# A change to a kernel

A Trainium2 kernel in raw Bass. Each change is traced through the code before it is run; then its result is given, and at the end why.

## The inputs

From the reference program:

~~~python
kernel_name = 'mk_gnn_resnorm_d1_gnn_r8_07de26'
~~~

The reference program's inputs, by name, type and shape:

~~~text
x: float32 [12500, 64]
src: int32 [400000]
dst: int32 [400000]
L0_gnn_w_lin: float32 [64, 64]
L0_gnn_b_lin: float32 [64]
L0_gnn_enc_in_w: float32 [64, 192]
L0_gnn_enc_in_b: float32 [192]
L0_gnn_enc_out_w: float32 [64, 64]
L0_gnn_enc_out_b: float32 [64]
L0_gnn_enc_ff_w: float32 [64, 64]
L0_gnn_enc_ff_b: float32 [64]
L0_gnn_pma_lin_w: float32 [64, 64]
L0_gnn_pma_lin_b: float32 [64]
L0_gnn_pma_seed: float32 [1, 64]
L0_gnn_pma_in_w: float32 [64, 192]
L0_gnn_pma_in_b: float32 [192]
L0_gnn_pma_out_w: float32 [64, 64]
L0_gnn_pma_out_b: float32 [64]
L0_gnn_pma_ff_w: float32 [64, 64]
L0_gnn_pma_ff_b: float32 [64]
L0_gnn_dec_in_w: float32 [64, 192]
L0_gnn_dec_in_b: float32 [192]
L0_gnn_dec_out_w: float32 [64, 64]
L0_gnn_dec_out_b: float32 [64]
L0_gnn_dec_ff_w: float32 [64, 64]
L0_gnn_dec_ff_b: float32 [64]
~~~

## The kernel

This version passes the check below. Parts that the changes do not touch are left out, as marked.

~~~python
from contextlib import ExitStack
import concourse.bass as bass
from concourse import mybir
ALU = mybir.AluOpType
ACT = mybir.ActivationFunctionType
F32 = mybir.dt.float32
I32 = mybir.dt.int32
BF16 = mybir.dt.bfloat16
AX_X = mybir.AxisListType.X
P = 128
D = 64
DEG = 32
QUADS = P // DEG
OCT = 8
PAIRS = OCT // 2
OCTS_PER_IT = P // (QUADS * OCT)
RING = 8
MASKED = -3.0e38
FLT_MAX = 3.4028234663852886e38
EPS = 1e-5
SAMPLES = 1250
SAMPLE_TILES = 10
ROW = 3 * D
CHUNK = 4
STAGED = 16
DIRECT = 4
DIRECT_BUFFER = (0, 1, 0, 2)
PERIOD = 16
L_SCORES = 1
L_SOFTMAX = 2
L_NORM = 3
L_ATTEND = 4
L_H2 = 4
L_FF = 4
L_PMA = 4
L_BACK = 5
L_MASK2 = 8
L_SEED = 8
L_SEED_T = 9
L_WEIGHTS = 10
L_POOL = 11
L_DEC1 = 12
L_DEC2 = 13
L_OUT = 14
L_Y = 15
AT_SEARCH = -6
AT_STRETCH = -8
AT_ROWS = -16
class Step:
    def __init__(self, group, at, octets):
        self.group, self.at, self.looped, self.octets = group, at, not isinstance(group, int), octets
    def octet(self, lag):
        n = self.group * PERIOD + (self.at - lag)
        return n if self.looped else min(n, self.octets)
    def batch(self, lag):
        return self.group * (PERIOD // 2) + (self.at - lag) // 2
    def iteration(self, lag):
        return self.group * (PERIOD // 4) + (self.at - lag) // 4
    def round(self, lag):
        return self.group * (PERIOD // RING) + (self.at - lag) // RING
    def slot(self, lag, n):
        return (self.at - lag) % n
    def has(self, lag):
        return self.looped or 0 <= self.at - lag < self.octets
    def has_batch(self, lag):
        return (self.at - lag) % 2 == 0 and (self.looped or 0 <= self.at - lag < self.octets)
    def has_even(self, lag):
        return self.has_iteration(lag) and (self.at - lag) // 4 % 2 == 0
    def has_odd(self, lag):
        return self.has_iteration(lag) and (self.at - lag) // 4 % 2 == 1
    def has_iteration(self, lag):
        return (self.at - lag) % 4 == 0 and (self.looped or 0 <= self.at - lag < self.octets)
def wait(eng, sem, count):
    if isinstance(count, int) and count <= 0:
        return
    eng.wait_ge(sem, count)
def wait_apart(eng, sem, count, passed):
    if isinstance(count, int) and count <= 0:
        return
    eng.wait_ge(sem, count)
    if not isinstance(count, int):
        eng.sem_inc(passed, 1)
def gnn_kernel(nc, a, out):
    x, src, dst = a["x"], a["src"], a["dst"]
    w = {k[len("L0_gnn_"):]: v for k, v in a.items() if k.startswith("L0_gnn_")}
    N, E = x.shape[0], src.shape[0]
    ITS = -(-N // P)
    NPAD = ITS * P
    LAST = N - (ITS - 1) * P
    FULL = ITS - 1
    CHUNKS = -(-ITS // CHUNK)
    OCTETS = -(-N // (QUADS * OCT))
    STRIDE = E // SAMPLES
    WIN = STRIDE + DEG
    assert x.shape[1] == D and SAMPLES * STRIDE == E and STRIDE % DEG == 0 and WIN < 512 and ITS % 2 == 0
    SAMPLE_ROWS = SAMPLES // SAMPLE_TILES
    assert (SAMPLES - 1) // 16 * 16 == SAMPLES - 2 and ITS - (CHUNKS - 1) * CHUNK == 2 and CHUNKS > STAGED
    assert STAGED * CHUNK * ROW == RING * OCT * ROW
    BITS = 9
    def tiles_of(octet):
        if not isinstance(octet, int):
            return OCT
        return min(max(-(-N // QUADS) - octet * OCT, 0), OCT)
    LOOP_FROM = L_Y + 1
    GROUPS = (OCTETS - LOOP_FROM) // PERIOD - 1
    LOOP_TO = LOOP_FROM + PERIOD * GROUPS
    END = OCTETS + L_Y
    EARLY = (LOOP_TO - 1 - L_Y) // OCTS_PER_IT + 1
    NORM_PARTS = 7
    PARTS = [(EARLY * i // NORM_PARTS, EARLY * (i + 1) // NORM_PARTS) for i in range(NORM_PARTS)] + [(EARLY, ITS)]
    assert LOOP_TO + 1 + 2 * NORM_PARTS < END
    with ExitStack() as ctx:
        def sb(name, shape, dt=F32):
            return ctx.enter_context(nc.sbuf_tensor(name, shape, dt))
        def sem(name):
            return ctx.enter_context(nc.semaphore(name))
        win_table = nc.dram_tensor("win_table", (SAMPLES, 2 * WIN), I32).ap()
        table = nc.dram_tensor("node_table", (N, ROW), F32).ap()
# ... lines 119 to 122 left out
        h2 = sb("h2", [P, 2, 512])
        xb = sb("xb", [P, 2, 512])
# ... lines 125 to 129 left out
        top = sb("top", [P, 16])
# ... lines 131 to 133 left out
        count_turned = sb("count_turned", [P, DEG])
# ... lines 135 to 157 left out
        quad_of = sb("quad_of", [P, QUADS])
# ... lines 159 to 178 left out
        COLS = ["b_lin", "ff_b", "pma_b", "seed", "bq2", "bk2", "bv2", "bo2", "bff2", "bv3", "bo3", "bff3",
                "qs", "b1", "b3", "c2", "bv1", "bo1", "bq1", "q_b"]
        col = {n: i for i, n in enumerate(COLS)}
        def c_(n, rows_=D):
            return cols[0:rows_, col[n]:col[n] + 1]
# ... lines 184 to 191 left out
        win_idx = sb("win_idx", [P, 2], I32)
        win_first = sb("win_first", [P, DIRECT])
        win_elem = sb("win_elem", [P, DIRECT], I32)
        windows = sb("windows", [P, 3, 2 * WIN + DEG], I32)
        odd_row = sb("odd_row", [P, 1])
        odd_idx = sb("odd_idx", [P, 1], I32)
        odd_turned = sb("odd_turned", [P, 2, DEG], I32)
        below = sb("below", [P, 1])
        below_i = sb("below_i", [P, 1], I32)
        upto = sb("upto", [P, 1])
        below_bits = sb("below_bits", [P, BITS], I32)
        bit_of = sb("bit_of", [P, BITS], I32)
        count = sb("count", [P, 2, 1])
        count_quad = sb("count_quad", [P, 2, QUADS])
        staged = gathered[:, :, :].rearrange("p s n -> p (s n)").rearrange("p (c n) -> p c n", c=STAGED)
        turned = qT[:, 0:2, 0:2 * P]
        ps = ctx.enter_context(nc.psum_tensor("ps", [P, 8, 512], F32))
        B_Q, B_HX, B_S, B_AV, B_FF, B_POOL, B_SEED = 0, 1, 2, 4, 5, 6, 7
        ps_scores = ps[:, B_S:B_S + 2, :].rearrange("p h n -> p (h n)").rearrange("p (h n) -> p h n", h=2)[:, :, 0:256]
        ps_slots = ps_scores.rearrange("p h (t j) -> p h t j", j=DEG)
        ps_iota = ps[:, B_S, 256:256 + DEG]
        ps_seed = ps[:, B_SEED, 0:P]
        ps_seedT = ps[:, B_POOL, P:2 * P]
        ps_fin = ps[:, B_POOL, 2 * P:3 * P]
        psf = ps[:, :, :].rearrange("p b n -> p (b n)")
        ps_samples = psf[:, 5 * 512:5 * 512 + SAMPLES]
# ... lines 218 to 252 left out
        bits_ok = sem("bits_ok")
        shifted = sem("shifted")
        count_ok = sem("count_ok")
# ... lines 256 to 265 left out
        ff_ps = sem("ff_ps")
        xb_sb = sem("xb_sb")
        pma_ps = sem("pma_ps")
# ... lines 269 to 273 left out
        s_sb = sem("s_sb")
        s_top = sem("s_top")
        s_diff = sem("s_diff")
# ... lines 277 to 312 left out
        def steps(eng, body):
            for t in range(LOOP_FROM):
                body(Step(0, t, OCTETS))
            with eng.Fori(0, GROUPS) as group:
                for k in range(PERIOD):
                    body(Step(group, LOOP_FROM + k, OCTETS))
            for t in range(LOOP_TO, END + 1):
                body(Step(0, t, OCTETS))
        WEIGHT_LOADS = []
        def vec(name, lo=0, hi=D):
            return w[name][lo:hi].rearrange("(n o) -> n o", o=1)
        def load(dst_ap, src_ap):
            WEIGHT_LOADS.append((dst_ap, src_ap))
        FIRST_LOADS = [(wlin[0:D, :], w["w_lin"]), (wraw, w["enc_in_w"]), (mats["enc_out"][:, :], w["enc_out_w"]),
# ... lines 327 to 352 left out
        DIAG_LOADS = [(ff_diag[0:D, 0:D], w["enc_ff_w"]), (ff_diag[D:P, D:P], w["enc_ff_w"]),
                      (pma_diag[0:D, 0:D], w["pma_lin_w"]), (pma_diag[D:P, D:P], w["pma_lin_w"])]
        ALL_WEIGHTS = 16 * (len(WEIGHT_LOADS) + len(DIAG_LOADS))
        POOL_CONSTS = 4
        X_PARTS = [(0, 12), (12, 32), (32, 52), (52, 76), (76, FULL)]
        def part_of(m):
            return sum(1 for lo, _ in X_PARTS if lo <= m) - 1 if m < FULL else len(X_PARTS)
        def by_partition(t):
            return t[0:FULL * P].rearrange("(p m) d -> p m d", m=FULL)
        @block.sync
        def _(sp):
# ... lines 364 to 386 left out
            for c, edges in enumerate((dst, src)):
# ... lines 388 to 390 left out
                sp.dma_start(win_table[whole:SAMPLES, c * WIN:(c + 1) * WIN],
                             bass.AP(tensor=edges.tensor, offset=whole * STRIDE, ap=[[E - WIN - whole * STRIDE, 2], [1, WIN]])
                             ).then_inc(table_in, 16)
            def odd_rows(b, count):
                wait_apart(sp, odd_turned_ready, count, sp_passed)
                for q in range(QUADS):
                    _, at = nc.values_load_multi_w_load_instructions(
                        odd_turned[DEG * q:DEG * q + 1, b, :], engines=(mybir.EngineType.SP,), min_val=0,
                        max_val=SAMPLES - 1, skip_runtime_bounds_check_because="a count of the samples, less one")
                    for j in range(DEG):
                        sp.dma_start(windows[DEG * q + j:DEG * q + j + 1, 1 + b, 0:2 * WIN],
                                     win_table[bass.ds(at[j], 1), :]).then_inc(odd_in[b][q], 16)
            sp.wait_ge(table_in, 64)
            with sp.Fori(0, (ITS - 6) // 4) as pair:
# ... lines 405 to 408 left out
            for part, (lo, end) in enumerate(PARTS):
                sp.wait_ge(normed, part + 1)
                hi = min(end, ITS - 1)
                sp.dma_start(by_partition(out)[:, lo:hi, :], rows[:, lo:hi, :]).then_inc(out_done, 16)
# ... lines 413 to 418 left out
        def _(pool):
# ... lines 420 to 423 left out
            pool.wait_ge(pool_zero, 1)
            def one_where_zero(view, pattern, base, mult=1):
                nc.gpsimd.affine_select(out=view, in_=view, compare_op=ALU.not_equal, fill=1.0, base=base,
                                        pattern=pattern, channel_multiplier=mult).then_inc(pool_cst, 1)
            one_where_zero(ident[:, :], [[-1, P]], 0)
            def gather_windows(even, at):
                wait_apart(pool, win_idx_ready, even - 1, pool_passed)
                pool.indirect_dma_start(
                    out=windows[:, 0, 0:2 * WIN], out_offset=None, in_=win_table,
                    in_offset=bass.IndirectOffsetOnAxis(ap=win_idx[:, at:at + 1], axis=0)).then_inc(win_in[0], 16)
            def gather_direct(u):
                pool.wait_ge(win_elem_ready, u + 1)
                for c, edges in enumerate((dst, src)):
                    pool.indirect_dma_start(
                        out=windows[:, DIRECT_BUFFER[u], c * WIN:(c + 1) * WIN], out_offset=None,
                        in_=edges.rearrange("(n o) -> n o", o=1),
                        in_offset=bass.IndirectOffsetOnAxis(ap=win_elem[:, u:u + 1], axis=0)).then_inc(win_in[DIRECT_BUFFER[u]], 16)
            for u in range(2):
                gather_direct(u)
            for i in range(len(tab_out)):
                stored = 2 if i == len(tab_out) - 1 else 8
                pool.wait_ge(tab_out[i], 16 * stored)
            def step(s):
                if not s.has(0):
                    return
                if not s.looped and s.at in (0, 4):
                    u = 2 + s.at // 4
                    pool.wait_ge(idx_ready, u - 1)
                    gather_direct(u)
                if s.has_even(AT_STRETCH) and (s.looped or s.at >= 8):
                    wait_apart(pool, idx_ready, s.iteration(AT_STRETCH) - 1, pool_passed)
                    if not s.looped and s.at == 8:
                        pool.wait_ge(table_in, 64)
                    gather_windows(s.round(AT_STRETCH), s.slot(AT_STRETCH, PERIOD) // RING)
                wait_apart(pool, av_ps, s.octet(RING - 1), pool_passed)
                if s.has_iteration(0):
                    wait_apart(pool, idx_ready, s.iteration(0) + 1, pool_passed)
                first = s.slot(0, PERIOD) * OCT
                for t in range(tiles_of(s.octet(0))):
                    pool.indirect_dma_start(
                        out=gathered[:, s.slot(0, RING), t * ROW:(t + 1) * ROW], out_offset=None, in_=table,
                        in_offset=bass.IndirectOffsetOnAxis(
                            ap=idx[:, first // DEG, first % DEG + t:first % DEG + t + 1], axis=0),
                    ).then_inc(g_in[s.slot(0, RING)], 16)
            steps(pool, step)
        @block.tensor
        def _(pe):
# ... lines 471 to 478 left out
            def both(t):
                return t.rearrange("p a b -> p (a b)")
# ... lines 481 to 489 left out
            def turn_x(c):
                last = min((c + 1) * CHUNK, ITS)
                for i in sorted({part_of(m) for m in range(c * CHUNK, last)}):
                    pe.wait_ge(x_in[i], 16)
                wait(pe, x_copied, c - 1)
                for k in range((last - c * CHUNK) // 2):
                    m = c * CHUNK + 2 * k
                    mm = pe.transpose(ps[:, c % 2, k * P:(k + 1) * P],
                                      rows[:, m:m + 2, :].rearrange("p m d -> p (m d)"), ident[:, :])
                mm.then_inc(x_turned, 1)
# ... lines 500 to 538 left out
            def turn(s, c, bank):
                for p in range(PAIRS):
                    lo = 2 * p * ROW + c
                    mm = pe.transpose(ps[:, bank, p * P:(p + 1) * P],
                                      gathered[:, s.slot(0, RING), lo:lo + 2 * ROW - 2:3], ident[:, :])
                return mm
            def step(s):
# ... lines 546 to 564 left out
                if s.has_iteration(L_WEIGHTS):
                    wait(pe, p2_norm, s.iteration(L_WEIGHTS) + 1)
                    pe.transpose(ps_seedT, scores2[:, :], ident[:, :]).then_inc(seedT_ps, 1)
                if s.has(L_BACK):
                    if s.has(1):
                        wait(pe, h_sb, s.octet(0))
                    else:
                        wait(pe, back_sb, s.octet(L_BACK))
                    wait(pe, xp_sb, s.octet(L_BACK - 1))
                    for p in range(PAIRS):
                        mm = pe.transpose(ps[:, B_HX, p * P:(p + 1) * P],
# ... lines 576 to 578 left out
                    if c == 0:
                        wait(pe, s2_sb, s.iteration(L_BACK))
                    for p in range(PAIRS):
                        mm = pe.matmul(ps_seed[DEG * c:DEG * c + DEG, :], seed_u[:, 6 - 2 * p:38 - 2 * p],
# ... lines 583 to 585 left out
                if s.has(L_FF):
                    wait(pe, xp_sb, s.octet(L_FF))
                    wait(pe, h2_sb, s.octet(L_FF - 1))
                    pe.matmul(ps[:, B_FF, :], ff_diag[:, :], h2[:, s.slot(L_FF, 2), :], start=True, stop=True
                              ).then_inc(ff_ps, 1)
                if s.has_iteration(L_POOL):
                    wait(pe, weights2_ok, s.iteration(L_POOL) + 1)
                    wait(pe, y_ok, s.iteration(L_POOL))
                    wait(pe, back_sb, s.octet(L_POOL - OCTS_PER_IT))
                    for c in range(OCTS_PER_IT):
                        mm = pe.matmul(ps[DEG * c:DEG * c + DEG, B_POOL, :],
# ... lines 597 to 603 left out
                if s.has_iteration(L_OUT):
                    if s.has_iteration(L_WEIGHTS):
                        wait(pe, weights2_ok, s.iteration(L_WEIGHTS) + 1)
                    fin_op(s, L_OUT, decr_ok, ps_fin[:, 0:D], decr, ident)
                if s.has(0):
                    wait(pe, q_sb, s.octet(0))
                    landed = tiles_of(s.octet(0))
                    if landed:
                        pe.wait_ge(g_in[s.slot(0, RING)], s.round(0) * (16 * OCT) + 16 * landed)
                    turn(s, 0, B_Q).then_inc(q_ps, 1)
                    if s.has(L_BACK):
                        wait(pe, back_sb, s.octet(L_BACK - 1))
                    else:
                        wait(pe, h_sb, s.octet(0))
                    turn(s, 1, B_HX).then_inc(h_ps, 1)
                if s.has(L_PMA):
                    wait(pe, xb_sb, s.octet(L_PMA - 1))
                    pe.matmul(ps[:, B_FF, :], pma_diag[:, :], xb[:, s.slot(L_PMA, 2), :], start=True, stop=True
                              ).then_inc(pma_ps, 1)
                if s.has_batch(L_SCORES):
                    wait(pe, p_norm, s.batch(L_SCORES))
                    wait(pe, q_sb, s.octet(L_SCORES - 2))
                    wait_apart(pe, h_sb, s.octet(L_SCORES - 2), pe_passed)
                    if s.has_iteration(L_SCORES):
                        m = s.iteration(L_SCORES)
                        wait_apart(pe, count_ok, m + 1, pe_passed)
                        par = s.slot(L_SCORES, RING) // OCTS_PER_IT
                        pe.matmul(ps_counts[:, 0:QUADS], fold, count_quad[:, par, :], start=True, stop=True)
                        pe.matmul(ps_counts[:, QUADS:QUADS + 1], pool_perm, count[:, par, :], start=True, stop=True)
                    for par in range(2):
                        for p in range(PAIRS):
                            for q in range(QUADS):
                                for h in range(2):
                                    lo = p * P + DEG * q
                                    hi = D * h
                                    mm = pe.matmul(
                                        ps[DEG * q:DEG * q + DEG, B_S + h,
                                           (PAIRS * par + p) * DEG:(PAIRS * par + p + 1) * DEG],
                                        qT[hi:hi + D, s.slot(L_SCORES - par, 4), lo:lo + DEG],
# ... lines 643 to 645 left out
            def fin_op(s, lag, ready, out_, lhs, rhs):
                wait_apart(pe, ready, s.iteration(lag) + 1, pe_passed)
                if rhs is ident:
                    mm = pe.transpose(out_, lhs[:, :], rhs[0:lhs.shape[0], 0:lhs.shape[0]])
                else:
                    mm = pe.matmul(out_, lhs[:, :], rhs[:, :], start=True, stop=True)
                mm.then_inc(fin_ps, 1)
            steps(pe, step)
        @block.scalar
        def _(act):
            def copy(o, i):
                return nc.scalar.activation(o, i, ACT.Copy)
            for d_, s_ in FIRST_LOADS:
                act.dma_start(d_, s_).then_inc(w_first, 16)
            def turned_x(c):
                width = P * (min((c + 1) * CHUNK, ITS) - c * CHUNK) // 2
                act.wait_ge(x_turned, c + 1)
                wait(act, tab_ps, c - 1)
                copy(turned[:, c % 2, 0:width], ps[:, c % 2, 0:width]).then_inc(x_copied, 1)
# ... lines 665 to 674 left out
            def step(s):
                if s.has_iteration(L_DEC2):
                    wait(act, fin_ps, s.iteration(L_DEC2) * 6 + 2)
                    nc.scalar.activation(hid1[:, :], ps_fin[0:D, :], ACT.Identity, bias=c_("b1")).then_inc(hid1_ok, 1)
                if s.has_iteration(L_OUT):
                    wait(act, fin_ps, s.iteration(L_OUT) * 6 + 4)
                    nc.scalar.activation(hid2[:, :], ps_fin[0:D, :], ACT.Identity, bias=c_("b3")).then_inc(hid2_ok, 1)
                if s.has_iteration(L_SEED_T):
                    wait(act, s2_diff, s.iteration(L_SEED_T) + 1)
                    nc.scalar.activation(scores2[:, :], scores2[:, :], ACT.Exp).then_inc(p2_exp, 1)
                if s.has_iteration(L_DEC1):
                    wait(act, fin_ps, s.iteration(L_DEC1) * 6 + 1)
                    copy(pooledT[:, :], ps_fin[0:D, :]).then_inc(pooledT_ok, 1)
                if s.has(L_BACK):
                    act.wait_ge(back_ps, s.octet(L_BACK - 1))
                    wait(act, pool_ps, s.iteration(L_BACK) - 1)
                    copy(xp_rows[:, s.slot(L_BACK, RING), :], ps[:, B_HX, :]).then_inc(back_sb, 1)
                if s.has_batch(L_SOFTMAX):
                    wait(act, s_diff, s.batch(L_SOFTMAX) + 1)
                    nc.scalar.activation(ps_scores, ps_scores, ACT.Exp).then_inc(p_exp, 1)
                if s.has(0):
                    act.wait_ge(q_ps, s.octet(-1))
                    wait(act, s_ps, s.batch(4) + 1)
                    nc.scalar.activation(qT[:, s.slot(0, 4), :], ps[:, B_Q, :], ACT.Identity, bias=c_("q_b", P)
                                         ).then_inc(q_sb, 1)
                    act.wait_ge(h_ps, s.octet(-1))
                    wait(act, h2_sb, s.octet(RING - 1))
                    copy(hT[:, s.slot(0, RING), :], ps[:, B_HX, :]).then_inc(h_sb, 1)
                if s.has(L_PMA):
                    act.wait_ge(pma_ps, s.octet(L_PMA - 1))
                    wait(act, seed_ps, s.octet(L_PMA + 1))
                    nc.scalar.activation(xp[:, s.slot(L_PMA, 2), :], ps[:, B_FF, :], ACT.Relu,
                                         bias=c_("pma_b", P)).then_inc(xp_sb, 1)
                if not s.looped and s.at == LOOP_TO + 2:
                    deviation(0, EARLY, 1)
            def deviation(lo, hi, n):
                act.wait_ge(ln_ok, 5 * n)
                nc.scalar.activation(lnv[:, 3, lo:hi], lnv[:, 2, lo:hi], ACT.Sqrt, bias=eps[:, 0:1], scale=1.0
                                     ).then_inc(ln_std, 1)
# ... lines 714 to 716 left out
        def _(dve):
            V = nc.vector
            chained = [0]
            def link(ins):
                chained[0] += 1
                ins.then_inc(dve_chain, 1)
                dve.wait_ge(dve_chain, chained[0])
# ... lines 724 to 750 left out
            def weights_done(ins, n):
                ins.then_inc(w_tab, 1)
                dve.wait_ge(w_tab, n)
# ... lines 754 to 769 left out
            V.tensor_tensor(sample_diag[:, :, :],
                            ident[0:SAMPLE_ROWS, 0:SAMPLE_ROWS].unsqueeze(1).broadcast_to(
                                (SAMPLE_ROWS, SAMPLE_TILES, SAMPLE_ROWS)),
                            sample_f[:, :].unsqueeze(2).broadcast_to((SAMPLE_ROWS, SAMPLE_TILES, SAMPLE_ROWS)),
                            ALU.mult).then_inc(samples_sb, 1)
            dve.wait_ge(samples_ps, 3)
            last = V.tensor_copy(samples[:, :], ps_samples)
            last.then_inc(samples_read, 1)
            dve.wait_ge(samples_read, 1)
            link(V.memset(samples[:, 0:1], -1.0))
            def count_rows(u, h, count):
                V.tensor_scalar(flags[0][:, :], samples[:, :], node_f[:, bass.ds(u, 1)], None, ALU.is_lt, ALU.add,
                                accum_out=win_row[:, h:h + 1]).then_inc(sampled, 1)
                dve.wait_ge(sampled, count)
            def even_rows_of(u, half, at):
                count_rows(u, at, half + 3)
                V.tensor_scalar(win_idx[:, at:at + 1], win_row[:, at:at + 1], -1.0, None, ALU.add).then_inc(win_idx_ready, 1)
            def odd_rows_of(u, b, count):
                V.tensor_scalar(flags[0][:, :], samples[:, :], node_f[:, bass.ds(u, 1)], None, ALU.is_lt, ALU.add,
                                accum_out=odd_row[:, :]).then_inc(odd_row_ok, 1)
                dve.wait_ge(odd_row_ok, count)
                V.tensor_scalar(odd_idx[:, :], odd_row[:, :], -1.0, None, ALU.add).then_inc(odd_idx_ok, 1)
                wait_apart(dve, odd_idx_ok, count, dve_passed)
                V.transpose(odd_turned[:, b, :], odd_idx[:, :].broadcast_to((P, DEG))).then_inc(odd_turned_ready, 1)
            def elements_of(u):
                count_rows(u, u % 2, u + 1)
                V.tensor_scalar(win_first[:, u:u + 1], win_row[:, u % 2:u % 2 + 1], -1.0, float(STRIDE), ALU.add, ALU.mult
                                ).then_inc(win_first_ok, 1)
                dve.wait_ge(win_first_ok, u + 1)
                V.tensor_scalar(win_elem[:, u:u + 1], win_first[:, u:u + 1], float(E - WIN), None, ALU.min
                                ).then_inc(win_elem_ready, 1)
            def even_landed(half):
                direct = 2 if not isinstance(half, int) else min(half + 1, 2)
                dve.wait_ge(win_in[0], half * 16 + (16 + 16 * direct))
            def odd_landed(b, times):
                for q in range(QUADS):
                    dve.wait_ge(odd_in[b][q], times * (16 * DEG))
            def search(u, h, buffer, at):
                dst_win = windows[:, buffer, 0:WIN]
                src_win = windows[:, buffer, WIN:2 * WIN + DEG]
                node = node_f[:, bass.ds(u, 1)]
                V.tensor_scalar(flags[1][:, :], dst_win, node, None, ALU.is_lt, ALU.add, accum_out=below[:, :]
                                ).then_inc(found, 1)
                V.tensor_scalar(flags[2][:, :], dst_win, node, None, ALU.is_le, ALU.add, accum_out=upto[:, :]
                                ).then_inc(found, 1)
                dve.wait_ge(found, u * 2 + 2)
                V.tensor_copy(below_i[:, :], below[:, :]).then_inc(found_int, 1)
                V.tensor_scalar(count[:, h, :], upto[:, :], below[:, :], float(DEG), ALU.subtract, ALU.min
                                ).then_inc(found_int, 1)
                dve.wait_ge(found_int, u * 2 + 2)
                V.tensor_tensor(below_bits[:, :], below_i[:, :].broadcast_to((P, BITS)), bit_of[:, :], ALU.bitwise_and
                                ).then_inc(bits_ok, 1)
                V.tensor_scalar(count_quad[:, h, :], quad_of[:, :], count[:, h, :], None, ALU.mult).then_inc(count_ok, 1)
                V.transpose(count_turned[:, :], count[:, h, :].broadcast_to((P, DEG))).then_inc(bits_ok, 1)
                wait_apart(dve, bits_ok, u * 2 + 2, dve_passed)
                V.tensor_copy(count_slot[:, bass.ds(u * DEG, DEG)], count_turned[:, :])
                for b in reversed(range(BITS)):
                    far = min((1 << b) - 1, WIN - (1 << b)) + DEG
                    V.copy_predicated(src_win[:, 0:far], below_bits[:, b:b + 1].broadcast_to((P, far)),
                                      src_win[:, 1 << b:(1 << b) + far]).then_inc(shifted, 1)
                    wait_apart(dve, shifted, u * BITS + (BITS - b), dve_passed)
                V.transpose(idx[:, at, :], src_win[:, 0:DEG]).then_inc(idx_ready, 1)
            elements_of(0)
            def table_odd(c):
                pairs = (min((c + 1) * CHUNK, ITS) - c * CHUNK) // 2
                dve.wait_ge(tab_ps, c + 1)
                if c >= STAGED:
                    dve.wait_ge(tab_out[(c - STAGED) // 8], 16 * 8)
                V.tensor_copy(staged[:, c % STAGED, :].rearrange("p (k h n) -> p k h n", k=2, h=2)[:, 0:pairs, 1, :],
                              ps[:, 2 + c % 2, 0:pairs * ROW].rearrange("p (k n) -> p k n", k=pairs)
                              ).then_inc(tab_odd, 1)
# ... lines 841 to 853 left out
            def mark(ins):
                marked[0] += 1
                ins.then_inc(prep, 1)
                dve.wait_ge(prep, marked[0])
# ... lines 858 to 884 left out
            def by_slot(ap):
                return ap.rearrange("p (t j) -> p t j", j=DEG)
            iota_slots = iota_j[:, :].unsqueeze(1).broadcast_to((P, 2, DEG))
            def step(s):
                if s.has(L_H2):
                    wait(dve, av_ps, s.octet(L_H2 - 1))
                    wait(dve, ff_ps, s.octet(L_H2 + 1))
                    V.scalar_tensor_tensor(h2[:, s.slot(L_H2, 2), :], ps[:, B_AV, :], c_("bo1", P),
                                           hT[:, s.slot(L_H2, RING), :], ALU.add, ALU.add).then_inc(h2_sb, 1)
                if s.has_iteration(L_WEIGHTS):
                    wait(dve, seedT_ps, s.iteration(L_WEIGHTS) + 1)
                    wait(dve, pool_ps, s.iteration(L_WEIGHTS))
                    V.tensor_tensor(
                        weights2[:, :, :, :],
                        ps_seedT.rearrange("p (c t) -> p c t", c=OCTS_PER_IT)[:, :, 0:OCT].unsqueeze(3).broadcast_to(
                            (P, OCTS_PER_IT, OCT, QUADS)),
                        quad_of[:, :].unsqueeze(1).unsqueeze(1).broadcast_to((P, OCTS_PER_IT, OCT, QUADS)),
                        ALU.mult).then_inc(weights2_ok, 1)
                if s.has_iteration(L_DEC2):
                    m = s.iteration(L_DEC2)
# ... lines 905 to 909 left out
                if s.has_batch(L_SOFTMAX):
                    n = s.batch(L_SOFTMAX)
                    dve.wait_ge(s_ps, n + 1)
                    V.tensor_tensor(
                        empty[:, :].rearrange("p (h t j) -> p h t j", h=2, j=DEG),
                        ps_iota.unsqueeze(1).unsqueeze(1).broadcast_to((P, 2, OCT, DEG)),
                        count_slot[:, bass.ds(n * 16, 16)].rearrange("p (t h) -> p h t", h=2).unsqueeze(3).broadcast_to(
                            (P, 2, OCT, DEG)), ALU.is_ge).then_inc(mask_ok, 1)
                    if s.has_iteration(L_SOFTMAX):
                        m = s.iteration(L_SOFTMAX)
                        V.tensor_copy(count_seed[:, bass.ds(m, 1), :].rearrange("p m a -> p (m a)"), ps_counts[:, 0:QUADS])
                        V.tensor_scalar(nonempty[:, bass.ds(m, 1)], ps_counts[:, QUADS:QUADS + 1], 0.0, None, ALU.is_gt
                                        ).then_inc(counts_read, 1)
                    dve.wait_ge(mask_ok, n + 1)
                    V.scalar_tensor_tensor(ps_scores, empty[:, :].rearrange("p (h n) -> p h n", h=2), MASKED, ps_scores,
                                           ALU.mult, ALU.add).then_inc(s_sb, 1)
                if s.has_batch(L_NORM):
                    pr = probs[:, s.slot(L_NORM, 4) // 2, :]
                    n = s.batch(L_NORM)
                    dve.wait_ge(p_exp, n + 1)
                    V.tensor_reduce(total[:, :].rearrange("p (h t) -> p h t", h=2), ps_slots, AX_X, ALU.add
                                    ).then_inc(p_sum, 1)
                if s.has_batch(L_NORM):
                    dve.wait_ge(p_sum, n + 1)
                    V.reciprocal(share[:, :], total[:, :]).then_inc(p_share, 1)
                if s.has_batch(L_NORM):
                    dve.wait_ge(p_share, n + 1)
                    V.tensor_tensor(pr.rearrange("p (h t j) -> p h t j", h=2, j=DEG), ps_slots,
                                    share[:, :].rearrange("p (h t) -> p h t", h=2).unsqueeze(3).broadcast_to(
                                        (P, 2, OCT, DEG)), ALU.mult).then_inc(p_norm, 1)
                part = -1 if s.looped else s.at - (LOOP_TO + 1)
                if part == 0:
                    moments(0, EARLY, 0)
                part = part // 2 - 1 if part % 2 == 0 and part // 2 <= NORM_PARTS else -1
                if part >= 0:
                    norm_shift(part)
                if s.has(L_FF):
                    wait(dve, ff_ps, s.octet(L_FF - 1))
                    wait(dve, pma_ps, s.octet(L_FF + 1))
                    V.scalar_tensor_tensor(xb[:, s.slot(L_FF, 2), :], ps[:, B_FF, :], c_("ff_b", P),
                                           h2[:, s.slot(L_FF, 2), :], ALU.add, ALU.max).then_inc(xb_sb, 1)
                if part >= 0:
                    norm_scale(part)
                if s.has_batch(L_SOFTMAX):
                    n = s.batch(L_SOFTMAX)
                    dve.wait_ge(s_sb, n + 1)
                    V.tensor_reduce(top[:, :].rearrange("p (h t) -> p h t", h=2), ps_slots, AX_X, ALU.max
                                    ).then_inc(s_top, 1)
                if s.has_batch(L_SOFTMAX):
                    dve.wait_ge(s_top, n + 1)
                    V.tensor_tensor(ps_slots, ps_slots,
                                    top[:, :].rearrange("p (h t) -> p h t", h=2).unsqueeze(3).broadcast_to(
                                        (P, 2, OCT, DEG)), ALU.subtract).then_inc(s_diff, 1)
                if s.has_batch(L_NORM):
                    dve.wait_ge(p_norm, n + 1)
                    wait(dve, av_ps, s.octet(L_NORM + 2))
                    to_diagonal(s, pr, 0, QUADS)
                if s.has_iteration(L_Y):
                    y_rows(s)
                if s.has_iteration(L_MASK2):
                    m = s.iteration(L_MASK2)
                    wait(dve, s2_sb, m)
                    dve.wait_ge(counts_read, m + 1)
                    V.tensor_tensor(empty2[:, :].rearrange("p (a j) -> p a j", j=DEG),
                                    iota_j[:, :].unsqueeze(1).broadcast_to((P, QUADS, DEG)),
                                    count_seed[:, bass.ds(m, 1), :].rearrange("p m a -> p (m a)").unsqueeze(2)
                                    .broadcast_to((P, QUADS, DEG)), ALU.is_ge).then_inc(m2_cmp, 1)
                    dve.wait_ge(m2_cmp, m + 1)
                    V.tensor_scalar(empty2[:, :], empty2[:, :], MASKED, None, ALU.mult).then_inc(m2_ok, 1)
                if s.has_iteration(L_SEED):
                    m = s.iteration(L_SEED)
                    dve.wait_ge(m2_ok, m + 1)
                    dve.wait_ge(seed_ps, s.octet(L_SEED - 4))
                    wait(dve, seedT_ps, m)
                    V.scalar_tensor_tensor(scores2[:, :], ps_seed, c_("c2", P), empty2[:, :], ALU.add, ALU.add
                                           ).then_inc(s2_sb, 1)
                if s.has_iteration(L_SEED):
                    m = s.iteration(L_SEED)
                    dve.wait_ge(s2_sb, m + 1)
                    V.tensor_reduce(top2[:, :], by_slot(scores2[:, :]), AX_X, ALU.max).then_inc(s2_top, 1)
                    dve.wait_ge(s2_top, m + 1)
                    V.tensor_tensor(by_slot(scores2[:, :]), by_slot(scores2[:, :]),
                                    top2[:, :].unsqueeze(2).broadcast_to((P, QUADS, DEG)), ALU.subtract
                                    ).then_inc(s2_diff, 1)
                if s.has_iteration(L_SEED_T):
                    m = s.iteration(L_SEED_T)
                    dve.wait_ge(p2_exp, m + 1)
                    V.tensor_reduce(total2[:, :], by_slot(scores2[:, :]), AX_X, ALU.add).then_inc(p2_sum, 1)
                    dve.wait_ge(p2_sum, m + 1)
                    V.reciprocal(share2[:, :], total2[:, :]).then_inc(p2_share, 1)
# ... lines 1000 to 1002 left out
                                    ).then_inc(p2_norm, 1)
                if s.has_iteration(L_POOL):
                    m = s.iteration(L_POOL)
                    dve.wait_ge(pool_ps, m + 1)
                    V.tensor_tensor(pool_part[:, :].rearrange("p (t d) -> p t d", d=D),
                                    ps[:, B_POOL, :].rearrange("p (t d) -> p t d", d=D),
                                    tile_of[:, :].unsqueeze(2).broadcast_to((P, OCT, D)), ALU.mult
                                    ).then_inc(pool_own, 1)
                    dve.wait_ge(pool_own, m + 1)
                    wait(dve, fin_ps, m * 6 - 5 if s.looped or m > 0 else 0)
                    V.tensor_reduce(pooled[:, :], pool_part[:, :].rearrange("p (t d) -> p d t", d=D), AX_X, ALU.add
                                    ).then_inc(pooled_ok, 1)
                if s.has_iteration(AT_SEARCH) and (s.looped or s.at >= 2):
                    u = s.iteration(AT_SEARCH)
                    for lag in (10, 9, 8, 7):
                        if s.has(lag):
                            dve.wait_ge(g_in[s.slot(lag, RING)], s.round(lag) * (16 * OCT) + 16 * OCT)
                    if s.has_even(AT_SEARCH):
                        even_landed(s.round(AT_SEARCH))
                        search(u, 0, 0, s.slot(AT_SEARCH, PERIOD) // OCTS_PER_IT)
                    elif not s.looped and u < DIRECT:
                        dve.wait_ge(win_in[2], 32)
                        search(u, 1, 2, u)
                    else:
                        b = s.slot(AT_SEARCH, PERIOD) // RING
                        odd_landed(b, s.group + (s.at - AT_SEARCH) // PERIOD)
                        search(u, 1, 1 + b, s.slot(AT_SEARCH, PERIOD) // OCTS_PER_IT)
                if s.has_even(AT_ROWS):
                    even_rows_of(s.iteration(AT_ROWS), s.round(AT_ROWS), s.slot(AT_ROWS, PERIOD) // RING)
                if s.has_odd(AT_ROWS):
                    odd_rows_of(s.iteration(AT_ROWS), s.slot(AT_ROWS, PERIOD) // RING, s.round(AT_ROWS) - 1)
            def to_diagonal(s, pr, first, last):
                for q in range(first, last):
                    lo = DEG * q
                    V.transpose(probs_diag[lo:lo + DEG, s.slot(L_NORM, 4) // 2, :, lo:lo + DEG],
                                pr[lo:lo + DEG, :].rearrange("p (t j) -> p t j", j=DEG)).then_inc(p_diag, 1)
            def out_rows(s):
                m = s.iteration(L_OUT)
                if s.has_iteration(L_WEIGHTS):
                    dve.wait_ge(seedT_ps, s.iteration(L_WEIGHTS) + 1)
                dve.wait_ge(fin_ps, m * 6 + 5)
                V.scalar_tensor_tensor(dec[:, :], ps_fin[0:D, :], c_("bff3"), hid2[:, :], ALU.add, ALU.max
                                       ).then_inc(dec_ok, 1)
                dve.wait_ge(dec_ok, m + 1)
                V.tensor_scalar(decr[:, :], dec[:, :], 0.0, FLT_MAX, ALU.max, ALU.min).then_inc(decr_ok, 1)
            def y_rows(s):
                if s.at == L_Y:
                    for i in range(len(x_in)):
                        dve.wait_ge(x_in[i], 16)
                m = s.iteration(L_Y)
                dve.wait_ge(fin_ps, m * 6 + 6)
                row = rows[:, bass.ds(m, 1), :].rearrange("p m d -> p (m d)")
                V.scalar_tensor_tensor(row, ps_fin[:, 0:D], nonempty[:, bass.ds(m, 1)], row, ALU.mult, ALU.add
                                       ).then_inc(y_ok, 1)
                dve.wait_ge(y_ok, m + 1)
                V.bn_stats(stats[:, bass.ds(m, 1), :].rearrange("p m n -> p (m n)"), row).then_inc(stats_ok, 1)
            def moments(lo, hi, before):
                dve.wait_ge(stats_ok, hi)
                mean, half, var = (lnv[:, i, lo:hi] for i in range(3))
                done = 5 * before
                V.tensor_tensor(mean, stats[:, lo:hi, 1], stats[:, lo:hi, 4], ALU.add).then_inc(ln_ok, 1)
                V.tensor_tensor(half, stats[:, lo:hi, 1], stats[:, lo:hi, 4], ALU.subtract).then_inc(ln_ok, 1)
                V.tensor_tensor(var, stats[:, lo:hi, 2], stats[:, lo:hi, 5], ALU.add).then_inc(ln_ok, 1)
                dve.wait_ge(ln_ok, done + 3)
                V.scalar_tensor_tensor(half, half, D / 4.0, half, ALU.mult, ALU.mult).then_inc(ln_ok, 1)
                V.tensor_scalar(mean, mean, 0.5, None, ALU.mult)
                dve.wait_ge(ln_ok, done + 4)
                link(V.tensor_tensor(var, var, half, ALU.add))
                V.tensor_scalar(var, var, 1.0 / D, None, ALU.mult).then_inc(ln_ok, 1)
            def by_row(part, i):
                lo, hi = PARTS[part]
                return lnv[:, i, lo:hi].unsqueeze(2).broadcast_to((P, hi - lo, D))
            def norm_shift(part):
                lo, hi = PARTS[part]
                if lo in (0, EARLY):
                    first, last = (0, EARLY) if lo == 0 else (EARLY, ITS)
                    dve.wait_ge(ln_std, 1 if lo == 0 else 2)
                    V.reciprocal(lnv[:, 4, first:last], lnv[:, 3, first:last]).then_inc(ln_inv, 1)
                V.tensor_tensor(rows[:, lo:hi, :], rows[:, lo:hi, :], by_row(part, 0), ALU.subtract
                                ).then_inc(ln_shifted, 1)
            def norm_scale(part):
                lo, hi = PARTS[part]
                dve.wait_ge(ln_inv, 1 if lo < EARLY else 2)
                dve.wait_ge(ln_shifted, part + 1)
                V.tensor_tensor(rows[:, lo:hi, :], rows[:, lo:hi, :], by_row(part, 4), ALU.mult).then_inc(normed, 1)
            steps(dve, step)
            moments(EARLY, ITS, 1)
            norm_shift(NORM_PARTS)
            norm_scale(NORM_PARTS)
_OUT = (12500, 64)
def kernel(**inputs):
# ... lines 1094 to 1098 left out
    for name, value in inputs.items():
        arr = np.ascontiguousarray(value)
        arrays[f"in_{name}"] = arr
        args[name] = nc.dram_tensor(f"in_{name}", arr.shape, mybir.dt.from_np(arr.dtype), kind="ExternalInput").ap()
    out = nc.dram_tensor("out_rows", _OUT, F32, kind="ExternalOutput").ap()
# ... lines 1104 to 1107 left out
~~~

## The check

Each version is built for the chip and then run in the instruction-level simulator with its race detector on. The run must end, and the outputs must be finite and agree with the reference within bounds. A version can fail by a data race, a semaphore race, a deadlock, NaN or inf, wrong values, a read of memory that it has not written, or a refusal by the build. The simulator fills memory that was never written with NaN and refuses most reads of bytes that still belong to an earlier tile.

## Change 1, to the kernel above

~~~diff
--- before.py
+++ after.py
@@ -28,24 +28,25 @@
 PERIOD = 16
 L_SCORES = 1
 L_SOFTMAX = 2
-L_NORM = 3
-L_ATTEND = 4
-L_H2 = 4
-L_FF = 4
-L_PMA = 4
-L_BACK = 5
-L_MASK2 = 8
-L_SEED = 8
-L_SEED_T = 9
-L_WEIGHTS = 10
-L_POOL = 11
-L_DEC1 = 12
-L_DEC2 = 13
-L_OUT = 14
-L_Y = 15
-AT_SEARCH = -6
-AT_STRETCH = -8
-AT_ROWS = -16
+L_NORM = 2
+L_ATTEND = 3
+L_H2 = 3
+L_FF = 3
+L_PMA = 3
+L_BACK = 4
+L_MASK2 = 7
+L_SEED = 7
+L_SEED_T = 8
+L_WEIGHTS = 9
+L_POOL = 10
+L_DEC1 = 11
+L_DEC2 = 12
+L_OUT = 13
+L_Y = 14
+AT_SEARCH = -7
+AT_STRETCH = -9
+AT_EVEN_ROWS = -13
+AT_ODD_ROWS = -17
 class Step:
     def __init__(self, group, at, octets):
         self.group, self.at, self.looped, self.octets = group, at, not isinstance(group, int), octets
@@ -201,8 +202,8 @@
         upto = sb("upto", [P, 1])
         below_bits = sb("below_bits", [P, BITS], I32)
         bit_of = sb("bit_of", [P, BITS], I32)
-        count = sb("count", [P, 2, 1])
-        count_quad = sb("count_quad", [P, 2, QUADS])
+        count = sb("count", [P, 4, 1])
+        count_quad = sb("count_quad", [P, 4, QUADS])
         staged = gathered[:, :, :].rearrange("p s n -> p (s n)").rearrange("p (c n) -> p c n", c=STAGED)
         turned = qT[:, 0:2, 0:2 * P]
         ps = ctx.enter_context(nc.psum_tensor("ps", [P, 8, 512], F32))
@@ -446,13 +447,13 @@
             def step(s):
                 if not s.has(0):
                     return
-                if not s.looped and s.at in (0, 4):
-                    u = 2 + s.at // 4
+                if not s.looped and s.at in (0, 12 + AT_STRETCH):
+                    u = 2 + (s.at > 0)
                     pool.wait_ge(idx_ready, u - 1)
                     gather_direct(u)
-                if s.has_even(AT_STRETCH) and (s.looped or s.at >= 8):
+                if s.has_even(AT_STRETCH) and (s.looped or s.at >= 16 + AT_STRETCH):
                     wait_apart(pool, idx_ready, s.iteration(AT_STRETCH) - 1, pool_passed)
-                    if not s.looped and s.at == 8:
+                    if not s.looped and s.at == 16 + AT_STRETCH:
                         pool.wait_ge(table_in, 64)
                     gather_windows(s.round(AT_STRETCH), s.slot(AT_STRETCH, PERIOD) // RING)
                 wait_apart(pool, av_ps, s.octet(RING - 1), pool_passed)
@@ -627,7 +628,7 @@
                     if s.has_iteration(L_SCORES):
                         m = s.iteration(L_SCORES)
                         wait_apart(pe, count_ok, m + 1, pe_passed)
-                        par = s.slot(L_SCORES, RING) // OCTS_PER_IT
+                        par = s.slot(L_SCORES, PERIOD) // OCTS_PER_IT
                         pe.matmul(ps_counts[:, 0:QUADS], fold, count_quad[:, par, :], start=True, stop=True)
                         pe.matmul(ps_counts[:, QUADS:QUADS + 1], pool_perm, count[:, par, :], start=True, stop=True)
                     for par in range(2):
@@ -814,13 +815,13 @@
                                 ).then_inc(found, 1)
                 dve.wait_ge(found, u * 2 + 2)
                 V.tensor_copy(below_i[:, :], below[:, :]).then_inc(found_int, 1)
-                V.tensor_scalar(count[:, h, :], upto[:, :], below[:, :], float(DEG), ALU.subtract, ALU.min
+                V.tensor_scalar(count[:, at, :], upto[:, :], below[:, :], float(DEG), ALU.subtract, ALU.min
                                 ).then_inc(found_int, 1)
                 dve.wait_ge(found_int, u * 2 + 2)
                 V.tensor_tensor(below_bits[:, :], below_i[:, :].broadcast_to((P, BITS)), bit_of[:, :], ALU.bitwise_and
                                 ).then_inc(bits_ok, 1)
-                V.tensor_scalar(count_quad[:, h, :], quad_of[:, :], count[:, h, :], None, ALU.mult).then_inc(count_ok, 1)
-                V.transpose(count_turned[:, :], count[:, h, :].broadcast_to((P, DEG))).then_inc(bits_ok, 1)
+                V.tensor_scalar(count_quad[:, at, :], quad_of[:, :], count[:, at, :], None, ALU.mult).then_inc(count_ok, 1)
+                V.transpose(count_turned[:, :], count[:, at, :].broadcast_to((P, DEG))).then_inc(bits_ok, 1)
                 wait_apart(dve, bits_ok, u * 2 + 2, dve_passed)
                 V.tensor_copy(count_slot[:, bass.ds(u * DEG, DEG)], count_turned[:, :])
                 for b in reversed(range(BITS)):
@@ -923,6 +924,29 @@
                     dve.wait_ge(mask_ok, n + 1)
                     V.scalar_tensor_tensor(ps_scores, empty[:, :].rearrange("p (h n) -> p h n", h=2), MASKED, ps_scores,
                                            ALU.mult, ALU.add).then_inc(s_sb, 1)
+                if s.has_batch(L_SOFTMAX):
+                    n = s.batch(L_SOFTMAX)
+                    dve.wait_ge(s_sb, n + 1)
+                    V.tensor_reduce(top[:, :].rearrange("p (h t) -> p h t", h=2), ps_slots, AX_X, ALU.max
+                                    ).then_inc(s_top, 1)
+                if s.has_batch(L_SOFTMAX):
+                    dve.wait_ge(s_top, n + 1)
+                    V.tensor_tensor(ps_slots, ps_slots,
+                                    top[:, :].rearrange("p (h t) -> p h t", h=2).unsqueeze(3).broadcast_to(
+                                        (P, 2, OCT, DEG)), ALU.subtract).then_inc(s_diff, 1)
+                part = -1 if s.looped else s.at - (LOOP_TO + 1)
+                if part == 0:
+                    moments(0, EARLY, 0)
+                part = part // 2 - 1 if part % 2 == 0 and part // 2 <= NORM_PARTS else -1
+                if part >= 0:
+                    norm_shift(part)
+                if s.has(L_FF):
+                    wait(dve, ff_ps, s.octet(L_FF - 1))
+                    wait(dve, pma_ps, s.octet(L_FF + 1))
+                    V.scalar_tensor_tensor(xb[:, s.slot(L_FF, 2), :], ps[:, B_FF, :], c_("ff_b", P),
+                                           h2[:, s.slot(L_FF, 2), :], ALU.add, ALU.max).then_inc(xb_sb, 1)
+                if part >= 0:
+                    norm_scale(part)
                 if s.has_batch(L_NORM):
                     pr = probs[:, s.slot(L_NORM, 4) // 2, :]
                     n = s.batch(L_NORM)
@@ -937,29 +961,6 @@
                     V.tensor_tensor(pr.rearrange("p (h t j) -> p h t j", h=2, j=DEG), ps_slots,
                                     share[:, :].rearrange("p (h t) -> p h t", h=2).unsqueeze(3).broadcast_to(
                                         (P, 2, OCT, DEG)), ALU.mult).then_inc(p_norm, 1)
-                part = -1 if s.looped else s.at - (LOOP_TO + 1)
-                if part == 0:
-                    moments(0, EARLY, 0)
-                part = part // 2 - 1 if part % 2 == 0 and part // 2 <= NORM_PARTS else -1
-                if part >= 0:
-                    norm_shift(part)
-                if s.has(L_FF):
-                    wait(dve, ff_ps, s.octet(L_FF - 1))
-                    wait(dve, pma_ps, s.octet(L_FF + 1))
-                    V.scalar_tensor_tensor(xb[:, s.slot(L_FF, 2), :], ps[:, B_FF, :], c_("ff_b", P),
-                                           h2[:, s.slot(L_FF, 2), :], ALU.add, ALU.max).then_inc(xb_sb, 1)
-                if part >= 0:
-                    norm_scale(part)
-                if s.has_batch(L_SOFTMAX):
-                    n = s.batch(L_SOFTMAX)
-                    dve.wait_ge(s_sb, n + 1)
-                    V.tensor_reduce(top[:, :].rearrange("p (h t) -> p h t", h=2), ps_slots, AX_X, ALU.max
-                                    ).then_inc(s_top, 1)
-                if s.has_batch(L_SOFTMAX):
-                    dve.wait_ge(s_top, n + 1)
-                    V.tensor_tensor(ps_slots, ps_slots,
-                                    top[:, :].rearrange("p (h t) -> p h t", h=2).unsqueeze(3).broadcast_to(
-                                        (P, 2, OCT, DEG)), ALU.subtract).then_inc(s_diff, 1)
                 if s.has_batch(L_NORM):
                     dve.wait_ge(p_norm, n + 1)
                     wait(dve, av_ps, s.octet(L_NORM + 2))
@@ -1012,7 +1013,7 @@
                     wait(dve, fin_ps, m * 6 - 5 if s.looped or m > 0 else 0)
                     V.tensor_reduce(pooled[:, :], pool_part[:, :].rearrange("p (t d) -> p d t", d=D), AX_X, ALU.add
                                     ).then_inc(pooled_ok, 1)
-                if s.has_iteration(AT_SEARCH) and (s.looped or s.at >= 2):
+                if s.has_iteration(AT_SEARCH) and (s.looped or s.at >= 8 + AT_SEARCH):
                     u = s.iteration(AT_SEARCH)
                     for lag in (10, 9, 8, 7):
                         if s.has(lag):
@@ -1027,10 +1028,10 @@
                         b = s.slot(AT_SEARCH, PERIOD) // RING
                         odd_landed(b, s.group + (s.at - AT_SEARCH) // PERIOD)
                         search(u, 1, 1 + b, s.slot(AT_SEARCH, PERIOD) // OCTS_PER_IT)
-                if s.has_even(AT_ROWS):
-                    even_rows_of(s.iteration(AT_ROWS), s.round(AT_ROWS), s.slot(AT_ROWS, PERIOD) // RING)
-                if s.has_odd(AT_ROWS):
-                    odd_rows_of(s.iteration(AT_ROWS), s.slot(AT_ROWS, PERIOD) // RING, s.round(AT_ROWS) - 1)
+                if s.has_even(AT_EVEN_ROWS) and (s.looped or s.at >= 16 + AT_EVEN_ROWS):
+                    even_rows_of(s.iteration(AT_EVEN_ROWS), s.round(AT_EVEN_ROWS), s.slot(AT_EVEN_ROWS, PERIOD) // RING)
+                if s.has_odd(AT_ODD_ROWS) and (s.looped or s.at >= 20 + AT_ODD_ROWS):
+                    odd_rows_of(s.iteration(AT_ODD_ROWS), s.slot(AT_ODD_ROWS, PERIOD) // RING, s.round(AT_ODD_ROWS) - 1)
             def to_diagonal(s, pr, first, last):
                 for q in range(first, last):
                     lo = DEG * q
~~~

### Trace

1. Hunks in order.
 - Constants: `L_NORM` moves 3→2 and every later lag drops by one. `AT_SEARCH` is -7 and `AT_STRETCH` -9. `AT_ROWS` splits into `AT_EVEN_ROWS = -13` and `AT_ODD_ROWS = -17`.
 - `count` and `count_quad` go from 2 to 4 slots.
 - Pool: the direct gather of u=3 and the first even window gather move (`windows`, `win_in`).
 - PE: the `par` index of the count matmuls.
 - `search`: the slot becomes `at` instead of `h`.
 - DVE: max, subtract, norm parts and `L_FF` now stand before the sum/reciprocal/multiply of `L_NORM`; the old copy is removed with its waits `s_sb`, `s_top`, `ff_ps`, `pma_ps`, all of which reappear in the new copy.
 - DVE: the search guard and the two row guards.

2. Loop bounds. With N=12500, OCTETS=391 and ITS=98. `LOOP_FROM`=15, GROUPS=(376//16)-1=22, LOOP_TO=367, END=405. The assert gives 367+1+14=382<405. EARLY=(367-1-14)//4+1=89. Y of m runs at step 4m+14, so m=88 runs at 366, and `moments(0, EARLY, 0)` at 368 finds `stats_ok` 89. `deviation` is at ACT step 369 and `norm_shift(0)` at DVE step 370. ACT 369 needs only DVE work up to 369. The last Y (m=97) is at 402. This closes.

3. Softmax and norm in one step. Scores of batch n are at PE step 2n+1; softmax and norm are both at 2n+2. DVE runs mask, `s_sb`, max, `s_diff`, `L_FF`, then `dve.wait_ge(p_exp, n + 1)`. Can ACT reach Exp? Before it in step t stand, on steps divisible by 4, `fin_ps` and `s2_diff`, both from step t-1, and then `back_ps` (PE `L_BACK`, early in PE step t) and `pool_ps >= iteration(L_BACK)-1`. At t=14 that is 1, and pool 0 ran at step 10. Exp waits for `s_diff`, which DVE has issued. `L_FF` before it needs `ff_ps`, whose PE wait is `h2_sb` from the top of DVE's step. No cycle. Leaving the old order would have put the norm ahead of `s_diff`; the move is what prevents that.

4. Bank B_S. PE's next scores wait `p_norm >= s.batch(L_SCORES)`: at step 2n+1 that is n, from DVE step 2n. Exp and DVE alternate through `s_diff` and `p_exp`, and only B_FF is read between. For SBUF, `to_diagonal` waits `av_ps >= t-4`; at t=2n+2 this is 2n-2, covering batch n-2, the last user of the same half of `probs_diag`. Attend of octet 2n is at 2n+3. Its `p_diag` wait is in lines left out.

5. Does Y against POOL deadlock, now that both fall on even steps? At t=14 PE's POOL waits `y_ok >= 1`, and DVE reaches Y after its norm. That norm needs Exp, which needs `back_ps`; PE issues BACK and FF before POOL. `s_ps` came from PE step 13. The cycle does not form. OUT at 13 waits `weights2_ok` and `decr_ok`. The weights are formed early in DVE's step; the call of `out_rows` is left out, but its printed waits are `seedT_ps`, `fin_ps` and DVE's own `dec_ok`, and hid2 stands early in ACT's step.

6. Back, seed and pool spacing. PE BACK waits `xp_sb >= t-3`, i.e. octet t-4, which ACT's PMA made at step t-1. ACT's xp waits `seed_ps >= t-4`, freeing slot t-5. Pool i at 4i+10 waits `back_sb >= 4i+4`, the last octet copied at 4i+7. `xp_rows` of octet 4i+8 at 4i+12 waits `pool_ps >= i+1`. DVE's seed at 4i+7 waits `seed_ps >= 4i+4`. `counts_read` m+1 comes at 4m+2, before MASK2 at 4m+7. All hold. The place of `ps_counts` is in lines left out, so its bank cannot be checked. If in B_S, step 4 covers it.

7. Count slots. Search u is at DVE step 4u-7 and writes slot ((at+7)%16)//4 = u%4; u=2 at step 1 gives 2, u=3 at 5 passes `u`, u=6 at 17 gives 24%16//4=2. PE reads ((t-1)%16)//4 at t=4m+1, which is m%4. Two slots would have let search m+2 (step 4m+1) overwrite what PE reads at 4m+1. With four, the overwriter is m+4 at 4m+9, where DVE has passed `av_ps >= 4m+7`, incremented in PE step 4m+9, after the scores. The reads are ordered.

8. Stale lags: `for lag in (10, 9, 8, 7)` is unchanged while the search moved. Search u overwrites `idx` of u-4, whose gathers are octets 4u-16 to 4u-13. At t=4u-7 the lags give 4u-17 to 4u-14, so octet 4u-13 = t-6 is not waited for. Is this an unordered write against a DMA's read of `idx`? First case: u=4, t=9, octet 3. DVE's step 9 begins with `wait(dve, av_ps, s.octet(L_H2 - 1))`, value 7. That attend (octet 6) belongs to PE step 9, behind PE step 3's `pe.wait_ge(g_in[s.slot(0, RING)], ...)` with all 128 of octet 3. The Trainium skill's DMA page says the full count means the data has landed, and matmuls complete in program order. In the loop, u=6 at t=17: octet 11, `av_ps` 15, PE past step 16. Last, u=97 at t=381: octet 375, `av_ps` 379. The missing lag is covered through PE.
 The added octet 4u-17 raises no false count: its slot's next round is gathered only after its `av_ps`.

9. Direct windows. Buffer 0 receives u=0 (32) and u=2 (32); the search at step 1 wants half=1: 16+16+32=64. Pool issues u=2 at step 0 after `idx_ready` 1. u=3 goes at Pool step 3 into buffer 2 and is searched at step 5 with 32. Even u=4: Pool step 7, `idx_ready >= 3` (searches 0 to 2), `win_idx_ready >= 1`, searched at step 9 with 2*16+48=80. Correct.

10. Even rows. u=4 at DVE step 3: round 2, `sampled` 5 after four elements, slot 0. u=6 at 11: slot 1; u=8 at 19 in the loop, slot 0. Pool reads (16%16)//8=0 at step 7 and 1 at step 15. `win_idx` of u is rewritten at 4u+3, after `even_landed` at 4u-7. The last, u=96, is at 371 in the tail.

11. Odd rows. u=5 at step 3: count 1, b=0. u=7 at 11: count 2, b=1. u=9 at 19: count 3, b=0. Search 5 at 13 uses b=0, times 20//16=1; search 7 at 21 uses b=1, times 1; search 9 at 29, times 2. SP writes buffer 1+b after `odd_turned_ready` (4u-17), past the search of u-4 (4u-23). At step 3 even and odd rows share `flags[0]`, but `dve.wait_ge(sampled, count)` stands between the writes. u=97 is at 371, so none is lost. SP's loop body is left out, but order and number of increments are unchanged.

12. Legality and space. The reordered DVE operations keep their operands; `count` and `count_quad` grow by 40 bytes a partition. `AT_ROWS` has no remaining printed use.

13. Weighing. No printed line gives a fault. The riskiest access is the `idx` transpose against the gather of octet t-6, closed by `wait(dve, av_ps, s.octet(L_H2 - 1))` behind PE's `g_in` wait. What remains is unseen: the bank of `ps_counts` and the attend's wait. The forecast is that this version passes.

Verdict before the run: it passes the check (chance of passing: 86 in 100).

### Result

The version passed the check. It also gave the right result on a Trainium2 chip.

## Why change 1 passed

A near version failed with a data race:

~~~text
RaceCondition: Single-core race (core 0)
READ(count_quad) without proper synchronization with prior op WRITE(count_quad) which is DVE instruction #149, but this READ is only synchronized with DVE instructions through #143.
Prior Instruction I-10408 : DVE TensorScalarPtr out=[dt.float32@count_quad_set:[[8, 128], [1, 4]]] in=[dt.float32@quad_of_set:[[4, 128], [1, 4]], dt.float32@count_set:[[2, 128], [1, 1]]] op0=AluOpType.mult reverse0=False op1=AluOpType.bypass reverse1=False apply_transpose=False is_tensor_scalar_addr=False is_scalar_tensor_tensor=False is_tensor_tensor_scan=False negate_second_output=False  update:S[count_ok]++1
[cut]
~~~

From that version to this one:

~~~diff
--- before.py
+++ after.py
@@ -203,6 +203,6 @@
         below_bits = sb("below_bits", [P, BITS], I32)
         bit_of = sb("bit_of", [P, BITS], I32)
-        count = sb("count", [P, 2, 1])
-        count_quad = sb("count_quad", [P, 2, QUADS])
+        count = sb("count", [P, 4, 1])
+        count_quad = sb("count_quad", [P, 4, QUADS])
         staged = gathered[:, :, :].rearrange("p s n -> p (s n)").rearrange("p (c n) -> p c n", c=STAGED)
         turned = qT[:, 0:2, 0:2 * P]
@@ -629,5 +629,5 @@
                         m = s.iteration(L_SCORES)
                         wait_apart(pe, count_ok, m + 1, pe_passed)
-                        par = s.slot(L_SCORES, RING) // OCTS_PER_IT
+                        par = s.slot(L_SCORES, PERIOD) // OCTS_PER_IT
                         pe.matmul(ps_counts[:, 0:QUADS], fold, count_quad[:, par, :], start=True, stop=True)
                         pe.matmul(ps_counts[:, QUADS:QUADS + 1], pool_perm, count[:, par, :], start=True, stop=True)
@@ -816,11 +816,11 @@
                 dve.wait_ge(found, u * 2 + 2)
                 V.tensor_copy(below_i[:, :], below[:, :]).then_inc(found_int, 1)
-                V.tensor_scalar(count[:, h, :], upto[:, :], below[:, :], float(DEG), ALU.subtract, ALU.min
+                V.tensor_scalar(count[:, at, :], upto[:, :], below[:, :], float(DEG), ALU.subtract, ALU.min
                                 ).then_inc(found_int, 1)
                 dve.wait_ge(found_int, u * 2 + 2)
                 V.tensor_tensor(below_bits[:, :], below_i[:, :].broadcast_to((P, BITS)), bit_of[:, :], ALU.bitwise_and
                                 ).then_inc(bits_ok, 1)
-                V.tensor_scalar(count_quad[:, h, :], quad_of[:, :], count[:, h, :], None, ALU.mult).then_inc(count_ok, 1)
-                V.transpose(count_turned[:, :], count[:, h, :].broadcast_to((P, DEG))).then_inc(bits_ok, 1)
+                V.tensor_scalar(count_quad[:, at, :], quad_of[:, :], count[:, at, :], None, ALU.mult).then_inc(count_ok, 1)
+                V.transpose(count_turned[:, :], count[:, at, :].broadcast_to((P, DEG))).then_inc(bits_ok, 1)
                 wait_apart(dve, bits_ok, u * 2 + 2, dve_passed)
                 V.tensor_copy(count_slot[:, bass.ds(u * DEG, DEG)], count_turned[:, :])
~~~

The easiest break was the reuse of `count` and `count_quad`. Search u now runs at DVE step 4u-7, and PE reads the counts of iteration m at step 4m+1, where the only printed wait on them is `wait_apart(pe, count_ok, m + 1, pe_passed)`.

With two slots, selected by `h`, the next writer of that slot is search m+2, also at step 4m+1. No wait there makes DVE follow PE's matmuls. `count_ok` orders the read after its own write, not before the next one. The near version fails in this way: the read is "only synchronized with DVE instructions through #143", while the multiply #149 has already written `count_quad`. The message does not name the search; #149 is likely that of m+2.

The passing kernel used two slots safely. At `AT_SEARCH = -6` search m+2 ran at 4m+2, after that step's softmax `dve.wait_ge(s_ps, n + 1)`, which follows PE's step 4m+1 scores.

Here `count[:, at, :]`, `count_quad[:, at, :]` and `par = s.slot(L_SCORES, PERIOD) // OCTS_PER_IT` give four slots. The next writer is m+4 at 4m+9, long after DVE passed the `s_ps` wait of step 4m+2. The rule comes from the code and the message: for a slot that one engine reads and another engine's compute instruction writes next, that write needs a wait that covers the last read.

The trace in hindsight. The forecast was right. Step 7 decided it: it placed search m+2 and the PE read both at 4m+1, and the four-slot writer at 4m+9. Its `av_ps` closure holds. The `s_ps` wait at 4m+2 closes it earlier. 

Step 13 ranked the `idx` transpose as riskiest. The near version's run shows that, with two slots, `count_quad` was the place that broke; with four it has room.

Left-out lines carried the bank of `ps_counts` in step 6, the attend's waits in step 4, the `out_rows` call in step 5 and SP's loop in step 11. Step 7 also leans on the unprinted search calls for u=0 and u=1. The pass settles these doubts for the simulator, and the chip run gave the right result.

To carry over. When a software-pipelined producer is moved one step earlier, recompute for every buffer it writes the step of the next write to the same slot against the step of the last read. Name the wait that makes the writer follow the reader, since a ready semaphore such as `count_ok` orders only the other direction.
